# A change to a kernel

A Trainium2 kernel in raw Bass. Each change is traced through the code before it is run; then its result is given, and at the end why.

## The inputs

From the reference program:

~~~python
kernel_name = 'mk_gnn_ffn_d1_gnn_r8_0ffe34'
~~~

The reference program's inputs, by name, type and shape:

~~~text
x: float32 [6250, 256]
src: int32 [100000]
dst: int32 [100000]
L0_gnn_W: float32 [256, 256]
L0_gnn_att_src: float32 [8, 32]
L0_gnn_att_dst: float32 [8, 32]
L0_gnn_bias: float32 [256]
L0_gnn_ln_scale: float32 [256]
L0_gnn_ln_bias: float32 [256]
L0_ffn_W_gat: float32 [256, 16]
L0_ffn_att_src: float32 [4, 4]
L0_ffn_att_dst: float32 [4, 4]
L0_ffn_b_gat: float32 [16]
L0_ffn_ln_gamma: float32 [16]
L0_ffn_ln_beta: float32 [16]
L0_ffn_W1: float32 [4, 256, 512]
L0_ffn_b1: float32 [4, 512]
L0_ffn_W2: float32 [4, 512, 256]
L0_ffn_b2: float32 [4, 256]
L0_ffn_edge_index: int32 [2, 131072]
~~~

## The kernel

This version passes the check below. Parts that the changes do not touch are left out, as marked.

~~~python
import concourse.bass as bass
from concourse import mybir
from contextlib import ExitStack
N = 6250
T = 49
NP = T * 128
D = 256
BLK = 128
CH = 4
NSL = 4
CG = 8
HB = 512
HW = 576
SPREAD = 16.0
PRE2 = 24
class Tick:
    def __init__(self, sem):
        self.sem, self.n = sem, 0
    def one(self):
        self.n += 1
        return self.sem, 1
    def now(self):
        return self.sem, self.n
class Graph:
    pass
def build(nc, x_d, src_d, dst_d, W_d, as_d, ad_d, bias_d, lns_d, lnb_d, Wg_d, gas_d, gad_d, bg_d, gam_d, bet_d,
          W1_d, b1_d, W2_d, b2_d, ei_d, out_d):
    f32, i32, u32, i16, u16, f16, b16 = (mybir.dt.float32, mybir.dt.int32, mybir.dt.uint32, mybir.dt.int16, mybir.dt.uint16,
                                          mybir.dt.float16, mybir.dt.bfloat16)
    ALU = mybir.AluOpType
    ACT = mybir.ActivationFunctionType
    X = mybir.AxisListType.X
    ctx = ExitStack()
    with ctx:
        def sb(name, shape, dt=f32):
            return ctx.enter_context(nc.sbuf_tensor(name, shape, dt))
        def pb(name, shape, dt=f32):
            return ctx.enter_context(nc.psum_tensor(name, shape, dt))
        def sem(name):
            return ctx.enter_context(nc.semaphore(name))
        def sems(names):
            return [sem(n) for n in names.split()]
        flags = sb("flags", [1, 16], i32)
        g1, g2 = Graph(), Graph()
        g1.n, g1.E, g1.J, g1.H, g1.C = 1, 100000, 782, 8, 32
        g2.n, g2.E, g2.J, g2.H, g2.C = 2, 131072, 1024, 4, 4
        for q in (g1, g2):
# ... lines 48 to 54 left out
            q.table = nc.dram_tensor(f"table{q.n}", (NP, q.P), f32).ap()
            q.asrc = nc.dram_tensor(f"asrc{q.n}", (NP, q.H), f32).ap()
            q.tm_d = nc.dram_tensor(f"tm{q.n}", (2 * q.K * 128,), i16).ap()
# ... lines 58 to 65 left out
        J1, K1, NC1 = g1.J, g1.K, g1.NCH
        J2, K2, NC2, W2 = g2.J, g2.K, g2.NCH, g2.W
        NG1 = NC1 // CG
        SECT = list(range(52, NC2 // W2, 2)) + [NC2 // W2]
        NSEC = len(SECT) - 1
        idx1f = sb("idx1", [128, 1664])
        g1.idx = idx1f[:, 0:NC1].bitcast(u32)
        g2.idx = sb("idx2", [128, NC2], u32)
        slots1 = nc.dram_tensor("slots1", (NC1 * BLK, 2), i32).ap()
        rowS_d = nc.dram_tensor("rowS", (J1, BLK), i32).ap()
        rowD_d = nc.dram_tensor("rowD", (J1, BLK), i32).ap()
        Y_d = nc.dram_tensor("Y", (25, 4, 128, 2 * D), f32).ap()
# ... lines 78 to 127 left out
        DR = Sall[:, 2048:3072].bitcast(f16).rearrange("p (s n) -> p s n", s=2)
# ... lines 129 to 138 left out
        dlT_d = nc.dram_tensor("dlT1", (K1 * 128, 128), f16).ap()
# ... lines 140 to 157 left out
        def tmp(i, dt, n=1024):
            ap = big[:, i * 1024:i * 1024 + n]
            return ap.bitcast(dt) if dt != f32 else ap
        def xtmp(i, dt, n=1024):
            ap = x_f[:, i * 1024:i * 1024 + n]
            return ap.bitcast(dt) if dt != f32 else ap
        src1, dst1, nxt1 = tmp(0, i32, 782), tmp(1, i32, 782), tmp(2, i32, 782)
        bI1, bF1, sc1 = tmp(3, i32, J1), tmp(4, f32, J1), tmp(5, f32, J1)
# ... lines 166 to 168 left out
        NV = 12
        half, sgn = small4[:, 0:64], small4[:, 64:128]
        NB = 8
        src2, dst2 = g2.idx[:, 0:1024].bitcast(i32), xtmp(0, i32)
        bF2 = x_f[:, 1024:1536].bitcast(f16)
        msk = [x_f[:, 1536 + 512 * n:2048 + 512 * n].bitcast(f16) for n in range(3)]
# ... lines 175 to 185 left out
        CT = [x_f[:, 7680 + 64 * n:7744 + 64 * n].bitcast(f16) for n in range(2)]
# ... lines 187 to 196 left out
        def turn_at(k):
            return 5 * k + 2
        def column(j):
            return j // HB * HB + j % 16 * (HB // 16) + j % HB // 16
        def hot_at(g):
            return 5 * (g // 4) + g % 4 + 3
        def hot_bank(g):
            return pbank[7 if g < HB // 4 + 2 else 5]
        W1s = early[:, 0:2048].rearrange("p (w k f) -> p w k f", w=2, k=2)
        W2s = early[:, 2048:4096].rearrange("p (w f d) -> p w f d", w=2, f=4)
        Gt2 = [z.rearrange("p (c r) -> p c r", r=g2.P) for z in (g1.dl[:, 0:512], g1.tab[:, 0:512], early[:, 4096:4608])]
        Mb = [z.bitcast(b16).rearrange("p (c w r) -> p c w r", w=3, c=W2) for z in (g1.tmf[:, 0:960], iota16[:, 128:1088])]
        S2 = Sall[:, 0:2048].bitcast(b16).rearrange("p (s c n) -> p s c n", s=2, c=W2)
        DR2 = Sall[:, 2048:3072].bitcast(f16).rearrange("p (s n) -> p s n", s=2)
        ST2 = STb[:, :].bitcast(b16).rearrange("p (s c n) -> p s c n", s=2, c=8)
        dlT2 = STb[:, 448:1024].bitcast(f16).rearrange("p (k n) -> p k n", n=128)
        dlT2_d = nc.dram_tensor("dlT2", (K2 * 128, 128), f16).ap()
# ... lines 214 to 219 left out
        NYB = len(Yb)
        groups = [(4 * i, 4) for i in range(12)] + [(48, 1)]
        blk = [(ei, gi) for ei in range(4) for gi in range(13)]
        Yr = [z.rearrange("p (e t d) -> p e t d", e=4, t=2) for z in
              [big[:, 2048 * n:2048 * n + 2048] for n in range(6)] +
              [early[:, 2048 * n:2048 * n + 2048] for n in range(2)] +
              [Gb[:, :, :, :].rearrange("p s c r -> p (s c r)")[:, 2048 * n:2048 * n + 2048] for n in range(2)]]
        NY = len(Yr)
        pe_pairs = list(range(1, 24, 3))
        pe_tiles = [(n, j) for n in pe_pairs for j in range(2)]
        out_a = [("diag", 0), ("diag", 1)]
        for q in range(len(pe_tiles)):
            out_a += [("evac", q)] + ([("diag", q + 2)] if q + 2 < len(pe_tiles) else [])
        out_at = {op: n + 4 for n, op in enumerate(out_a)}
        diag = g2.idx[:, 0:1024].bitcast(f32).rearrange("p (s e n) -> p s e n", s=2, e=4)
        def outs(n):
            return min(8 * (n + 1 - len([k for k in pe_pairs if k <= n])), 4 * (T - len(pe_tiles)))
        def wait_read(e, n):
            if n in pe_pairs:
                e.wait_ge(p_dn, len(downs) + pe_tiles.index((n, 1)) + 1)
            else:
                e.wait_ge(v_out, outs(n))
        l_e1, l_e2, l_w, l_row, l_blk, p_tm, s_map1, s_map2, p_hot = sems("l_e1 l_e2 l_w l_row l_blk p_tm s_map1 s_map2 p_hot")
        l_h = sems("l_h0 l_h1 l_h2 l_h3")
        s_c, s_v, s_stage, s_cnt, p_tot, s_pair, s_flag, s_fold = sems(
            "s_c s_v s_stage s_cnt p_tot s_pair s_flag s_fold")
        a_rs, s_mv, s_nb, a_xn, p_tr, v_xT, p_ft, a_hc, v_tw = sems("a_rs s_mv s_nb a_xn p_tr v_xT p_ft a_hc v_tw")
        s_bF1 = sem("s_bF1")
        s_pk, p_pk, s_map, p_map, s_ready, s_tab = sems("s_pk p_pk s_map p_map s_ready s_tab")
        l_fu, l_su, l_ru, l_tmu, l_tmlu, s_fu, s_pu, s_tu = sems("l_fu l_su l_ru l_tmu l_tmlu s_fu s_pu s_tu")
        l_ta, l_tg = sems("l_ta1 l_ta2"), sems("l_tg1 l_tg2")
        xs = {n: sem("x_" + n) for n in ("v", "p", "z", "m", "go_p", "end_p")}
        l_g = sems("l_g0 l_g1 l_g2")
        l_d1, s_dlT, v_oT, p_tp, a_w32, p_ad, v_z, a_ex, v_msg, p_sum, v_add = sems(
            "l_d1 s_dlT v_oT p_tp a_w32 p_ad v_z a_ex v_msg p_sum v_add")
        l_dr = sems("l_dr0 l_dr1")
        s_bF, v_mk, p_mk, s_dg, p_tot2, s_tm2, s_tails, s_base, p_ps, v_pk = sems(
            "s_bF v_mk p_mk s_dg p_tot2 s_tm2 s_tails s_base p_ps v_pk")
        s_lane, v_bv, a_av, p_pl, s_idx2 = sems("s_lane v_bv a_av p_pl s_idx2")
        l_x2 = sems("l_x2_0 l_x2_1 l_x2_2 l_x2_3 l_x2_4")
        s_xz, v_mid, a_mid, p_mid, g_mid, s_g, s_b3 = sems("s_xz v_mid a_mid p_mid g_mid s_g s_b3")
        s_self, a_self, s_start2 = sems("s_self a_self s_start2")
        names2 = "v_st v_oh a_tw p_ad v_z a_ex v_ms p_sm v_wh v_ad"
        main2 = dict(zip(names2.split(), sems(" ".join(n + "2" for n in names2.split()))))
        tail2 = dict(zip(names2.split(), sems(" ".join(n + "z" for n in names2.split()))))
        main2["l_g"], tail2["l_g"] = sems("l_gg0 l_gg1 l_gg2"), sems("l_gz0 l_gz1 l_gz2")
        main2["l_dr"], tail2["l_dr"] = sems("l_dq0 l_dq1"), sems("l_dz0 l_dz1")
        p_d2, a_d2, l_d2 = sems("p_d2 a_d2 l_d2")
        l_w1, l_y = sems("l_w10 l_w11"), sems("l_y0 l_y1 l_y2")
        p_up, a_gel, p_dn, v_y = sems("p_up a_gel p_dn v_y")
        s_sc, a_sc, v_out, l_o = sems("s_sc a_sc v_out l_o")
        l_yr = sems("l_yr0 l_yr1 l_yr2 l_yr3 l_yr4 l_yr5")
        l_y2 = l_yr + l_x2[0:4]
        DONE2 = SECT[0] * W2
        map1_bank = ((5, 6), (7, 4))
        def sort_order():
            yield 2000, [("keys",)]
            for b in range(T):
                yield 500, [("cmask", b)]
            for n in range(4):
                yield 3000, [("offsets", n)]
            yield 6000, [("map",)]
            yield 4000, [("tails",)]
            for w in range(2):
                yield 1500, [("row", w)]
            for b in range(T + 1):
                yield 2000, ([("pmask", b)] if b < T else []) + ([("pick", b - 1)] if b else [])
            for n in range(7):
                yield 4500, [("fields", n)]
            for n in range(9):
                yield 3300, [("codes", n)]
            yield 3000, [("lanes",)]
            for j in range(2 * HB + 8):
                ops = [("place", j - 8)] if j >= 8 else []
                if j < 2 * HB:
# ... lines 295 to 313 left out
        def sort_at(n):
            return sort_slots[n] if n < len(sort_slots) else []
        def ffn_order():
            def up(bi):
                for f in range(4):
                    if groups[blk[bi][1]][1] == 4:
                        yield [("up", bi, f, 0)]
                        yield [("up", bi, f, 1)]
                    else:
                        yield [("up", bi, f, 0), ("up", bi, f, 1)]
            def down(bi):
                for j in range(groups[blk[bi][1]][1]):
                    yield [("down", bi, j)]
# ... lines 327 to 342 left out
        def ffn_at(n):
            return [op for s in ffn_steps[taken[n]:taken[n + 1]] for op in s]
# ... lines 345 to 357 left out
        def sp_tile_map(sp, q, made, value, lt, ll):
            sp.wait_ge(made, value)
            for w in range(2):
                for k in range(q.K):
                    sp.dma_start(q.tm_d[(w * q.K + k) * 128:(w * q.K + k + 1) * 128].rearrange("(p o) -> p o", o=1),
                                 tci[:, w, k:k + 1]).then_inc(lt, 16)
            sp.wait_ge(lt, 16 * 2 * q.K)
            sp.dma_start(q.tm, q.tm_d.rearrange("(a n) -> a n", a=1)).then_inc(ll, 16)
# ... lines 366 to 390 left out
        def sp_rows2(sp, m, n, base):
            r = n - 2 * base
            if r >= 2:
                sp.wait_ge(m["v_st"], r - 1)
            sp.dma_start(DR2[:, n % 2, :], dlT2_d[8 * n:8 * n + 8, :].rearrange("c n -> (c n)").partition_broadcast(128)).then_inc(
                m["l_dr"][n % 2], 16)
        def sp_edges2(sp, m, lo, hi, base, fill):
            nf = 0
            sp_rows2(sp, m, 2 * lo, base)
            sp_rows2(sp, m, 2 * lo + 1, base)
            for i in range(lo, hi + 2):
                for u in range(4):
                    if u in (1, 2) and i + 1 < hi:
# ... lines 404 to 429 left out
        def sync_program(sp):
            sp.wait_ge(s_stage, 3)
            for buf, ap, o in ((src1, src_d, 0), (dst1, dst_d, 0), (nxt1, dst_d, 1)):
                n = g1.E - 127 * J1 - o
                for lo, hi in ((0, 112), (112, 127)):
                    sp.dma_start(buf[lo:hi, :], ap[o + lo * J1:o + hi * J1].rearrange("(p j) -> p j", j=J1)).then_inc(l_e1, 16)
                sp.dma_start(buf[127:128, 0:n], ap[o + 127 * J1:g1.E].rearrange("(p j) -> p j", p=1)).then_inc(l_e1, 16)
            for k in range(2):
                sp.dma_start(x_sb[:, 12 * k:12 * k + 12, :], xv[:, 12 * k:12 * k + 12, :]).then_inc(l_x2[k], 16)
# ... lines 439 to 498 left out
            sp.load([reg], flags[0:1, 4:5])
            sp_edges2(sp, main2, 0, SECT[0], 0, True)
            with sp.If_ne(reg, 0):
                sp.wait_ge(main2["v_ad"], DONE2)
                sp_edges2(sp, tail2, SECT[0], SECT[1], SECT[0], False)
                for n in range(1, NSEC):
                    sp.load([rn], flags[0:1, 4 + n:5 + n])
                    with sp.If_ne(rn, 0):
                        sp_edges2(sp, tail2, SECT[n], SECT[n + 1], SECT[0], False)
            sp.free_register(rn)
            sp.free_register(reg)
# ... lines 510 to 512 left out
            def yload(n):
                k = 1 if n == 24 else 2
                if n >= NY:
                    wait_read(sp, n - NY)
                sp.dma_start(Yr[n % NY][:, :, 0:k, :].rearrange("p e t d -> p e (t d)"),
                             Y_d[n, :, :, 0:k * D].rearrange("e p c -> p e c")).then_inc(l_y2[n % NY], 16)
# ... lines 519 to 525 left out
                if n < 24:
                    sp.dma_start(out_d[n * 256:n * 256 + 256, :].rearrange("(t p) d -> p t d", p=128),
                                 x_sb[:, 2 * n:2 * n + 2, :]).then_inc(l_o, 16)
                else:
                    sp.dma_start(out_d[48 * 128:N, :], x_sb[0:N - 48 * 128, 48, :]).then_inc(l_o, 16)
                if n + NY < 25:
                    yload(n + NY)
            sp.wait_ge(l_o, 16 * 25)
        def sp_true_peaks(sp, q, flagged, ready):
            reg = sp.alloc_register(f"sp_peak{q.n}")
            sp.wait_ge(s_flag, flagged)
            sp.load([reg], flags[0:1, q.n:q.n + 1])
            with sp.If_ne(reg, 0):
                sp.wait_ge(s_ready, ready)
                sp.dma_start(q.asrc.rearrange("(t p) h -> p t h", p=128), asall[:, :, 0:q.H]).then_inc(l_ta[q.n - 1], 16)
            sp.free_register(reg)
        def g_true_peaks(g, q, flagged, ready):
            reg = g.alloc_register(f"g_peak{q.n}")
            rows = (x_f[:, 1024:] if q.n == 1 else early)[:, 0:q.NCH * q.H].rearrange("p (c h) -> p c h", h=q.H)
            g.wait_ge(s_flag, flagged)
            g.load([reg], flags[0:1, q.n:q.n + 1])
            with g.If_ne(reg, 0):
                g.wait_ge(s_ready, ready)
                g.wait_ge(l_ta[q.n - 1], 16)
                for c in range(q.NCH):
                    g.indirect_dma_start(out=rows[:, c, :], out_offset=None, in_=q.asrc,
                                         in_offset=bass.IndirectOffsetOnAxis(ap=q.idx[:, c:c + 1], axis=0)).then_inc(
                        l_tg[q.n - 1], 16)
            g.free_register(reg)
        def g_edges2(g, m, lo, hi, base):
            for i in range(lo, hi):
                s, r = i % 3, i - base
                if m is main2 and i == 2:
                    g_true_peaks(g, g2, 3, 2)
                    g.wait_ge(s_tab, 2)
                    g.wait_ge(s_start2, 1)
                if r >= 3:
                    g.wait_ge(m["v_ms"], 6 * (r - 2))
                for k in range(W2):
                    c = i * W2 + k
                    g.indirect_dma_start(out=Gt2[s][:, k, :], out_offset=None, in_=g2.table,
                                         in_offset=bass.IndirectOffsetOnAxis(ap=g2.idx[:, c:c + 1], axis=0)).then_inc(m["l_g"][s], 16)
        def pool_program(g):
            imp = dict(allow_small_or_imprecise_dtypes=True)
            g.iota(iota[:, :], [[1, 128]], base=0, channel_multiplier=0, **imp).then_inc(s_c, 1)
            g.iota(pidx[:, :], [[128, 9]], base=0, channel_multiplier=1, **imp).then_inc(s_c, 1)
            g.iota(iota16[:, :], [[1, NC2]], base=0, channel_multiplier=0, **imp).then_inc(s_c, 1)
            g.memset(ones[:, :], 1.0).then_inc(s_c, 1)
            g.memset(epsc[:, :], 1e-5).then_inc(s_c, 1)
            g.memset(ones16[:, :], 1.0).then_inc(s_c, 1)
            g.wait_ge(s_c, 6)
            for out, op in ((ident, ALU.is_equal), (tri, ALU.is_gt), (ident16, ALU.is_equal)):
                g.affine_select(out=out[:, :], in_=ones[:, :], compare_op=op, fill=0.0, base=0, pattern=[[1, 128]],
                                channel_multiplier=-1).then_inc(s_c, 1)
            g.affine_select(out=rmask[:, :], in_=ones[:, 0:1], compare_op=ALU.is_gt, fill=0.0, base=N - 48 * 128,
                            pattern=[[0, 1]], channel_multiplier=-1).then_inc(s_c, 1)
            g.tensor_scalar(half, iota[:, 0:64], -0.5, None, ALU.add).then_inc(s_c, 1)
            g.wait_ge(l_row, 32)
            g.wait_ge(s_pair, 1)
            for k in range(K1):
                for rb, rd in ((R1S, rowS_d), (R1D, rowD_d)):
                    g.indirect_dma_start(out=rb[:, k, :], out_offset=None, in_=rd,
                                         in_offset=bass.IndirectOffsetOnAxis(ap=pairu[:, k:k + 1], axis=0)).then_inc(l_blk, 16)
            reg = g.alloc_register("g_flag0")
            g.wait_ge(s_flag, 1)
            g.load([reg], flags[0:1, 0:1])
            with g.If_ne(reg, 0):
                payu = tmp(8, i32, 2 * 832).rearrange("p (n w) -> p n w", w=2)
                g.wait_ge(s_pu, 1)
                g.wait_ge(l_fu, 16)
                for j in range(J1):
                    g.indirect_dma_start(out=slots1, out_offset=bass.IndirectOffsetOnAxis(ap=bI1.bitcast(u32)[:, j:j + 1], axis=0),
                                         in_=payu[:, j, :], in_offset=None, bounds_check=BLK * NC1 - 1,
                                         oob_is_err=False).then_inc(l_su, 16)
            g.free_register(reg)
            gb = Tick(s_b3)
            g.wait_ge(l_w, 16 * 15)
            for out, row in ((bias3, biasB), (lnb3, lnbB)):
                rest = row
                for n in range(3):
                    g.tensor_copy(b3part, rest).then_inc(*gb.one())
                    g.wait_ge(*gb.now())
                    g.tensor_scalar(out if n == 0 else b3row, b3part, ident[:, n:n + 1], None, ALU.mult).then_inc(*gb.one())
                    if n < 2:
                        g.tensor_tensor(b3rest, rest, b3part, ALU.subtract).then_inc(*gb.one())
                    g.wait_ge(*gb.now())
                    if n:
                        g.tensor_tensor(out, out, b3row, ALU.add).then_inc(*gb.one())
                        g.wait_ge(*gb.now())
                    rest = b3rest
            g.wait_ge(s_map, 3)
            for k in range(4):
                g.wait_ge(l_h[k], 16 * (13 if k == 0 else 12))
            for i in range(NG1):
                if i == 3:
                    g_true_peaks(g, g1, 2, 1)
                for k in range(CG):
                    c = i * CG + k
                    if i >= 3 and k % 4 == 0:
                        g.wait_ge(p_sum, ((i - 3) * CG + k + 4) // 2)
                    g.indirect_dma_start(out=G1[i % 3][:, k, :], out_offset=None, in_=g1.table,
                                         in_offset=bass.IndirectOffsetOnAxis(ap=g1.idx[:, c:c + 1], axis=0)).then_inc(l_g[i % 3], 16)
            gc = Tick(s_g)
            g.wait_ge(s_xz, 2)
            for kind, n in mid_g:
                if kind == "n":
                    uh = acc1[:, n, 0:256].rearrange("p (h c) -> p h c", c=32)
                    g.tensor_tensor(uh, uh, rec1[:, n, :].unsqueeze(2).broadcast_to([128, 8, 32]), ALU.mult).then_inc(g_mid, 1)
                    continue
                mv, rs, last = (mv2, rs2, "ag") if kind == "p2" else (mv3, rs3, "g3")
                o = slice(GL[n], GE[n] + 1)
                t, h = ((junk[:, o], off[:, o]) if kind == "p2" else (junk[:, T + GL[n]:T + GE[n] + 1], dd[:, o]))
                g.wait_ge(v_mid, v_at[(last, GE[n])])
                g.tensor_scalar(t, mv[:, o, 1], 1e-5, None, ALU.add).then_inc(*gc.one())
                g.wait_ge(*gc.now())
                g.tensor_scalar(rs[:, o].bitcast(i32), t.bitcast(i32), -0.5, 1597463007.0, ALU.mult, ALU.add).then_inc(*gc.one())
                g.tensor_scalar(h, t, -0.5, None, ALU.mult).then_inc(*gc.one())
                g.wait_ge(*gc.now())
                for step in range(3):
                    g.tensor_tensor(t, rs[:, o], rs[:, o], ALU.mult).then_inc(*gc.one())
                    g.wait_ge(*gc.now())
                    g.tensor_tensor(t, t, h, ALU.mult).then_inc(*gc.one())
                    g.wait_ge(*gc.now())
                    g.tensor_scalar(t, t, 1.5, None, ALU.add).then_inc(*gc.one())
                    g.wait_ge(*gc.now())
                    if step < 2 or kind == "p3":
                        g.tensor_tensor(rs[:, o], rs[:, o], t, ALU.mult).then_inc(*gc.one())
                        g.wait_ge(*gc.now())
                    else:
                        g.tensor_tensor(rs[:, o], rs[:, o], t, ALU.mult).then_inc(g_mid, 1)
                if kind == "p3":
# ... lines 657 to 663 left out
            g.load([reg], flags[0:1, 4:5])
            g_edges2(g, main2, 0, SECT[0], 0)
            with g.If_ne(reg, 0):
                g.wait_ge(main2["v_ad"], DONE2)
                g_edges2(g, tail2, SECT[0], SECT[1], SECT[0])
                for n in range(1, NSEC):
                    g.load([rn], flags[0:1, 4 + n:5 + n])
                    with g.If_ne(rn, 0):
                        g_edges2(g, tail2, SECT[n], SECT[n + 1], SECT[0])
            g.free_register(rn)
            g.free_register(reg)
        def a_features(a, q, i, m, rs, nb):
            if i < T:
                if m >= 2:
                    a.wait_ge(p_tr, m - 1)
                a.activation(xn[:, i % 2, :], x_sb[:, i, :], ACT.Identity, scale=rs[:, i:i + 1], bias=nb[:, i:i + 1]).then_inc(a_xn, 1)
            if 0 <= i - 2 < T:
                m2 = m - 2
                a.wait_ge(p_ft, m2 + 1)
                if m2 >= 4:
                    a.wait_ge(l_h[m2 % 4], 16 * (m2 // 4))
                a.copy(hrow[m2 % 4], pbank[2 + m2 % 2][:, 0:q.R]).then_inc(a_hc, 1)
        def a_sort(a, op):
            if op[0] == "turn":
                k = op[1]
                a.wait_ge(p_hot, turn_at(k))
                a.copy(CT[k % 2], hot_bank(4 * k)[:, 0:128]).then_inc(a_av, 1)
            if op[0] == "hot":
                g = op[1]
                a.wait_ge(p_hot, hot_at(g))
                if g >= 4:
                    a.wait_ge(p_pl, 4 * (g - 3))
                a.activation(Av[g % 4], hot_bank(g)[:, :], ACT.Relu).then_inc(a_av, 1)
        def a_ffn(a, op):
            if op[0] == "up" and op[3] == 1:
                _, bi, f, _ = op
                ei, gi = blk[bi]
                n, nt, b = 4 * bi + f, groups[gi][1], 5 + (4 * bi + f) % 2
                a.wait_ge(p_up, n + 1)
                if bi >= 2:
                    a.wait_ge(p_dn, last_down[bi - 2] + 1)
                a.activation(hh[:, bi % 2, f, 0:nt * 128], pbank[b][:, 0:nt * 128], ACT.Gelu,
                             bias=b1c[:, ei, f:f + 1]).then_inc(a_gel, 1)
        def a_edges2(a, m, lo, hi, base, fill, tag):
            regs = [a.alloc_register(f"acr{tag}_{k}") for k in range(W2)]
            nf = 0
            def tables(i, u):
                r = i - base
                if u == 0:
                    a.load(regs, g2.tm[0:1, i * W2:i * W2 + W2])
                    if r >= 2:
                        a.wait_ge(m["p_ad"], 4 * (r - 2) + 4)
                for k in range(u * CH, u * CH + CH):
                    t = a.copy(tabw[:, i % 2, 24 * k:24 * k + 24],
                               tab3f[:, bass.ds(a.snap(regs[k], min_val=0, max_val=T * 24), 24)])
                t.then_inc(m["a_tw"], 1)
            for u in range(4):
                tables(lo, u)
            for i in range(lo, hi + 2):
                for u in range(4):
                    if u == 0 and lo <= i - 1 < hi:
                        r = i - 1 - base
                        a.wait_ge(m["v_z"], 4 * r + 4)
# ... lines 727 to 736 left out
        def scalar_program(a):
# ... lines 738 to 813 left out
            a.load([reg], flags[0:1, 4:5])
            a_edges2(a, main2, 0, SECT[0], 0, True, "b")
            with a.If_ne(reg, 0):
                a.wait_ge(main2["v_ad"], DONE2)
                a_edges2(a, tail2, SECT[0], SECT[1], SECT[0], False, "z0")
                for n in range(1, NSEC):
                    a.load([rn], flags[0:1, 4 + n:5 + n])
                    with a.If_ne(rn, 0):
                        a_edges2(a, tail2, SECT[n], SECT[n + 1], SECT[0], False, f"z{n}")
            a.free_register(rn)
            a.free_register(reg)
# ... lines 825 to 852 left out
        GE = [7, 15, 23, 31, 39, 45, 48]
        LASTG = len(GE) - 1
        GL = [0] + [e + 1 for e in GE[:-1]]
        def group_of(i):
            return next(g for g, e in enumerate(GE) if i <= e)
# ... lines 858 to 912 left out
        def mid_A(i):
            return pbank[5 + i % 2][:, 0:256]
        def mid_B(i):
            return pbank[(7, 4)[i % 2]][:, 0:256]
        def mid_F(g):
            return pbank[2 + g % 2][:, 0:24 * (GE[g] - GL[g] + 1)].rearrange("p (t c) -> p t c", c=24)
        def p_features(pe, q, Wx, i, m):
            M = q.F + 2 * q.H
# ... lines 921 to 938 left out
        def p_map_row(pe, q, made, value, banks):
            pe.wait_ge(made, value)
            for k in range(q.K):
                t = pe.matmul(pbank[banks[k // 4]][0:1, 128 * (k % 4):128 * (k % 4) + 128], tcn[:, k:k + 1], ident[:, :],
                              start=True, stop=True)
            t.then_inc(p_tm, 1)
        def p_peaks(pe, q, n):
            H = q.H
            pe.wait_ge(s_pk, 2 * n + 1)
            pe.transpose(pbank[4][0:2 * H, 0:128], small[:, 0:2 * H], ident[:, :]).then_inc(p_pk, 1)
            pe.wait_ge(s_pk, 2 * n + 2)
            pe.matmul(pbank[4][:, 128:128 + 2 * H], ones[0:2 * H, :], small[0:2 * H, 0:2 * H], start=True, stop=True).then_inc(p_pk, 1)
        def peak_views(q):
            H = q.H
            return (Sb[:, 0, 1, 0:1], Sb[:, 0, 1, 8:8 + H],
                    (x_f[:, 1024:] if q.n == 1 else early)[:, 0:q.NCH * H].rearrange("p (c h) -> p c h", h=H), Sb[:, 1, 0, :],
                    Sb[:, 2:4, :, :].rearrange("p s c n -> p (s c n)")[:, 0:H * 128].rearrange("p (h n) -> p h n", n=128))
        def p_true_peaks(pe, q, flagged, ready):
            H = q.H
# ... lines 958 to 972 left out
        def p_sort(pe, op):
# ... lines 974 to 1017 left out
            if op[0] == "place":
                j = op[1]
                n, w = j % NB, j // HB
                A = Av[j // 4 % 4][:, j % 4 * 128:j % 4 * 128 + 128]
# ... lines 1022 to 1026 left out
        def p_ffn(pe, op):
# ... lines 1028 to 1041 left out
            if op[0] == "down":
# ... lines 1043 to 1052 left out
                t.then_inc(p_dn, 1)
        def p_edges2(pe, m, lo, hi, base, fill):
            nf = 0
            def lookups(n):
                i, u = divmod(n, 4)
                r = i - base
                pe.wait_ge(m["a_tw"], n - 4 * base + 1)
                pe.wait_ge(m["v_st"], 2 * r + u // 2 + 1)
                if r >= 2:
                    pe.wait_ge(m["v_z"], 4 * (r - 2) + 1)
                for k in range(u * CH, u * CH + CH):
                    t = pe.matmul(pbank[i % 2][:, 24 * k:24 * k + 24], ST2[:, k // 8, k % 8, :], tabw[:, i % 2, 24 * k:24 * k + 24],
                                  start=True, stop=True)
                t.then_inc(m["p_ad"], 1)
            for i in range(lo, hi + 2):
                for u in range(4):
                    for k in range(CH):
                        c = (i - 2) * W2 + u * CH + k
                        if c >= lo * W2:
                            rc = c - base * W2
                            if u == 0 and k == 0:
                                pe.wait_ge(m["v_ms"], 6 * (i - 2 - base) + 6)
# ... lines 1075 to 1087 left out
        def tensor_program(pe):
# ... lines 1089 to 1108 left out
            for i in range(NG1 + 2):
# ... lines 1110 to 1116 left out
                for k in range(CG):
# ... lines 1118 to 1130 left out
                    if k == 4 and i < NG1:
# ... lines 1132 to 1138 left out
                        for n in range(CG):
                            t = pe.matmul(pbank[1][:, n * 48:n * 48 + 48], ST1[:, i % 2, n, :],
                                          tab31s[:, bass.ds(pe.snap(regs[n // 2], min_val=0, max_val=T * 16), 16), :], start=True, stop=True)
                        t.then_inc(p_ad, 1)
                    for op in sort_at(i * CG + k):
# ... lines 1144 to 1192 left out
            pe.load([reg], flags[0:1, 4:5])
            p_edges2(pe, main2, 0, SECT[0], 0, True)
            with pe.If_ne(reg, 0):
                pe.wait_ge(main2["v_ad"], DONE2)
                p_edges2(pe, tail2, SECT[0], SECT[1], SECT[0], False)
                for n in range(1, NSEC):
                    pe.load([rn], flags[0:1, 4 + n:5 + n])
                    with pe.If_ne(rn, 0):
                        p_edges2(pe, tail2, SECT[n], SECT[n + 1], SECT[0], False)
            pe.free_register(rn)
            pe.free_register(reg)
# ... lines 1204 to 1212 left out
        def vector_program(v):
            c = Tick(s_v)
            def pair_block(out, in_, add):
                v.tensor_scalar(nchi[:, :], in_, float(add), None, ALU.add).then_inc(*c.one())
                v.wait_ge(*c.now())
                v.tensor_scalar(nchi[:, :], nchi[:, :], 7, 2046, ALU.logical_shift_right, ALU.bitwise_and).then_inc(*c.one())
                v.wait_ge(*c.now())
                v.tensor_copy(out, nchi[:, :]).then_inc(*c.one())
                v.wait_ge(*c.now())
            def prefix(cum, n):
                v.tensor_tensor_scan(cum, ones[:, 0:T], n, 0.0, ALU.mult, ALU.add).then_inc(*c.one())
                v.wait_ge(*c.now())
            def padded_chunks(cum):
                pair_block(nch[:, :], tot[:, :], 255)
                prefix(cum, nch[:, :])
            def offsets(cum):
                v.tensor_tensor(off[:, :], cum, nch[:, :], ALU.subtract).then_inc(*c.one())
                v.wait_ge(*c.now())
                v.tensor_scalar(off[:, :], off[:, :], 128.0, -1.0, ALU.mult, ALU.add).then_inc(*c.one())
                v.wait_ge(*c.now())
                v.tensor_tensor(off[:, :], off[:, :], pre[:, :], ALU.add).then_inc(*c.one())
                v.wait_ge(*c.now())
# ... lines 1235 to 1312 left out
            for n in range(2):
                for h, k0 in enumerate((0, 4)):
                    cols = min(NC1 - k0 * 128, 512)
                    v.wait_ge(p_map, 2 * n + h + 1)
                    v.tensor_copy((g1.idx if n == 0 else g1.dl[:, :])[:, k0 * 128:k0 * 128 + cols],
                                  pbank[map1_bank[n][h]][:, 0:cols]).then_inc(s_map, 1)
            v.wait_ge(s_map, 5)
# ... lines 1320 to 1324 left out
            regs = [v.alloc_register(f"dvr_{k}") for k in range(2 * PG)]
            def add(n):
                i, k = divmod(n, PG)
                rg = PG * (i % 2)
                if k == 0:
                    v.load(regs[rg:rg + PG], g1.tm[0:1, 2 * n:2 * n + CG:2])
                if n == 0:
                    v.wait_ge(a_rs, T + 2 - NV + 11)
                v.wait_ge(p_sum, n + 1)
                if n:
                    v.wait_ge(v_add, n)
                o = big[:, bass.ds(v.snap(regs[rg + k], min_val=0, max_val=T * g1.R), g1.R)]
                v.tensor_tensor(o, o, sbank[n % 3][:, 0:g1.R], ALU.add).then_inc(v_add, 1)
            def terms(e):
                v.wait_ge(p_ad, e + 1)
                if e:
                    v.wait_ge(v_z, 4 * e)
                v.tensor_reduce(adt[:, :, :], pbank[1][:, 0:CG * 48].rearrange("p (c w h) -> p c h w", w=3, h=16), X,
                                ALU.add).then_inc(v_z, 1)
            def rows(i):
                s = i % 2
                v.wait_ge(l_dr[s], 16 * (i // 2 + 1))
                if i >= 2:
                    v.wait_ge(p_tp, i - 1)
                v.tensor_scalar(ST1[:, s, :, :].rearrange("p c n -> p (c n)"), DR[:, s, :], pidx[:, 0:1], None,
                                ALU.is_equal).then_inc(v_oT, 1)
            def score(e):
                s = e % 2
                ar, zt = z1c[:, s, :, :], z1b[:, s, :, :]
                v.wait_ge(l_g[e % 3], 16 * CG * (e // 3 + 1))
                v.wait_ge(v_z, 4 * e + 1)
                v.tensor_tensor(ar, G1[e % 3][:, :, 256:264], adt[:, :, 0:8], ALU.add).then_inc(v_z, 1)
                v.wait_ge(v_z, 4 * e + 2)
                v.scalar_tensor_tensor(ar, ar, 0.2, ar, ALU.mult, ALU.max).then_inc(v_z, 1)
                v.wait_ge(v_z, 4 * e + 3)
                if e >= 2:
                    v.wait_ge(a_ex, e - 1)
                v.tensor_tensor(zt, ar, adt[:, :, 8:16], ALU.subtract).then_inc(v_z, 1)
            def messages(e, h):
                o = slice(2 * h, 2 * h + 2)
                hv = G1[e % 3][:, o, 0:256].rearrange("p c (h k) -> p c h k", k=32)
                if h == 0:
                    v.wait_ge(a_ex, e + 1)
                v.tensor_tensor(hv, hv, G1[e % 3][:, o, 256:264].unsqueeze(3).broadcast_to([128, 2, 8, 32]), ALU.mult).then_inc(v_msg, 1)
            v.wait_ge(s_tab, 1)
            v.wait_ge(s_ready, 1)
            v.wait_ge(s_map1, 4)
            for i in range(NG1 + 2):
                for k in range(CG):
                    if k % 2 == 1 and (i - 2) * CG + k >= 3:
                        add((i - 2) * PG + k // 2 - 1)
                    if 1 <= i <= NG1:
                        if k == 0:
                            terms(i - 1)
                        if k == 2:
                            score(i - 1)
                        if k >= 4:
                            messages(i - 1, k - 4)
                    if k == 1 and i < NG1:
# ... lines 1384 to 1484 left out
            v.load([reg], flags[0:1, 4:5])
            v_edges2(v, main2, 0, SECT[0], 0, True, "b")
            with v.If_ne(reg, 0):
                v.wait_ge(main2["v_ad"], DONE2)
                for n in range(NSEC):
                    def section():
                        v_edges2(v, tail2, SECT[n], SECT[n + 1], SECT[0], False, f"z{n}")
                        v.wait_ge(tail2["v_ad"], (SECT[n + 1] - SECT[0]) * W2)
                    if n == 0:
                        section()
# ... lines 1495 to 1499 left out
            v.free_register(reg)
            v.wait_ge(main2["v_ad"], DONE2)
            def bc16(ap):
                return ap.unsqueeze(1).broadcast_to([128, T, 16])
            def col(ap, n):
                return ap.unsqueeze(2).broadcast_to([128, T, n])
            def heads(ap):
                return ap.rearrange("p t (h c) -> p t h c", c=4)
            r1, m1, ct = late_r1, late_m1, late_ct
            v.tensor_scalar(r1, acc2[:, 0:T, 16:20], 1e-16, None, ALU.add).then_inc(*c.one())
# ... lines 1510 to 1573 left out
        def v_map_row(v, q, made, value, banks, w):
            v.wait_ge(p_tm, value)
            for n, bank in enumerate(banks):
                m = min(512, 128 * q.K - 512 * n)
                o = w * 128 * q.K + 512 * n
                v.tensor_scalar(q.tmf[0:1, o:o + m], pbank[bank][0:1, 0:m], float(2 * q.H if w else q.AR), None,
                                ALU.mult).then_inc(made, 1)
# ... lines 1581 to 1625 left out
        def v_index1(v, c, step):
# ... lines 1627 to 1650 left out
            if step == 10:
                v.tensor_scalar(sF, sF, float(N), None, ALU.add).then_inc(s_map, 1)
        def rstd(v, c, mv, rs, nb, lo, hi, n):
            v.wait_ge(a_rs, n)
            v.reciprocal(rs[:, lo:hi], rs[:, lo:hi]).then_inc(*c.one())
            v.wait_ge(*c.now())
            v.scalar_tensor_tensor(nb[:, lo:hi], mv[:, lo:hi, 0], -1.0, rs[:, lo:hi], ALU.mult, ALU.mult).then_inc(s_nb, 1)
        def v_unsorted(v, c, pair_block, prefix, padded_chunks, offsets, tile_counts):
            reg = v.alloc_register("v_flag0")
# ... lines 1660 to 1698 left out
        def shift_table(v, c, q, n):
            H = q.H
# ... lines 1701 to 1721 left out
        def finish_shift(v, c, q):
            H = q.H
# ... lines 1724 to 1741 left out
        def v_true_peaks(v, q, own):
            H = q.H
# ... lines 1744 to 1750 left out
            with v.If_ne(reg, 0):
# ... lines 1752 to 1760 left out
                with v.Fori(0, q.NCH) as i:
                    iv = v.snap(i, min_val=0, max_val=q.NCH - 1)
                    v.tensor_copy(xr, rows[:, bass.ds(iv, 1), :].rearrange("p c h -> p (c h)")).then_inc(xs["v"], 1)
                    v.tensor_copy(xd, q.dl[:, bass.ds(iv, 1)]).then_inc(xs["v"], 1)
                    v.wait_ge(xs["v"], 2)
                    v.tensor_scalar(Z, iota[:, :], xd, None, ALU.is_equal).then_inc(xs["v"], 1)
# ... lines 1767 to 1775 left out
                    v.wait_ge(xs["z"], H // 4)
                    v.load([rt], q.tm[0:1, bass.ds(iv + q.K * 128, 1)])
                    o = q.tab[:, bass.ds(v.snap(rt, min_val=0, max_val=T * 2 * H) + H, H)]
                    v.tensor_tensor(o, o, red, ALU.max).then_inc(xs["m"], 1)
                    v.wait_ge(xs["m"], 1)
# ... lines 1781 to 1786 left out
        def v_sort(v, c, op, tile_counts):
# ... lines 1788 to 1867 left out
            if op[0] == "tails":
                for n, gi in enumerate(SECT[:-1]):
                    v.tensor_scalar(flags[0:1, 4 + n:5 + n], g2.cum[0:1, 2 * T - 1:2 * T], float(W2 * gi), None, ALU.is_gt).then_inc(
                        s_tails, 1)
            if op[0] == "pick":
# ... lines 1873 to 1960 left out
            if op == ("fields", 6):
                v.memset(g2.idx[:, :], 0).then_inc(*c.one())
                v.memset(g2.dl[:, :], 512.0).then_inc(*c.one())
                v.memset(g2.dl16[:, :], 512.0).then_inc(*c.one())
# ... lines 1965 to 1971 left out
            if op[0] == "decode":
                w, step = op[1], op[2]
                R, E, M, L, A, Q = (t.bitcast(i32) for t in dcd)
# ... lines 1975 to 2010 left out
                if step == 3:
                    if w == 0:
                        o = slice(0, HW)
                    else:
                        reg = v.alloc_register("v_half")
                        v.load([reg], flags[0:1, 15:16])
                        o = bass.ds(v.snap(reg, min_val=0, max_val=NC2 - HW), HW)
                        v.free_register(reg)
                    v.tensor_tensor(Lf, Lf, Af, ALU.add).then_inc(*c.one())
                    v.wait_ge(*c.now())
                    v.tensor_scalar(g2.idx[:, o], Mf, -75.0, 0.0, ALU.add, ALU.max).then_inc(*c.one())
                    v.tensor_copy(g2.dl[:, o], Lf).then_inc(*c.one())
                    v.tensor_copy(g2.dl16[:, o], Lf).then_inc(s_idx2, 1)
# ... lines 2024 to 2027 left out
        def v_ffn(v, op):
            if op[0] == "down":
                _, bi, j = op
                ei = blk[bi][0]
                n = downs[(bi, j)]
                sl = slot_of[n] % NYB
                v.wait_ge(p_dn, n + 1)
                if slot_of[n] >= NYB:
                    v.wait_ge(l_y[sl], 16 * (slot_of[n] // NYB))
                v.tensor_tensor(Yb[sl][:, j % 2, :], pbank[(4, 7)[n % 2]][:, 0:D], b2B[:, ei, :], ALU.add).then_inc(v_y, 1)
        def v_edges2(v, m, lo, hi, base, fill, tag):
            regs = [v.alloc_register(f"dvr{tag}_{k}") for k in range(8)]
            nf = 0
            def onehot(n):
                i, u = divmod(n, 4)
                r = n - 4 * base
                if r >= 8:
                    v.wait_ge(m["p_sm"], (r - 8) * CH + CH)
                v.tensor_tensor(S2[:, i % 2, u * CH:u * CH + CH, :], iota16[:, 0:128].unsqueeze(1).broadcast_to([128, CH, 128]),
                                g2.dl16[:, n * CH:n * CH + CH].unsqueeze(2).broadcast_to([128, CH, 128]),
                                ALU.is_equal).then_inc(m["v_oh"], 1)
            def rows(i, h):
                r = 2 * (i - base) + h
                v.wait_ge(m["l_dr"][h], 16 * (i - base + 1))
                if r >= 2:
                    v.wait_ge(m["p_ad"], 2 * (r - 2) + 2)
                v.tensor_scalar(ST2[:, h, :, :].rearrange("p c n -> p (c n)"), DR2[:, h, :], pidx[:, 0:1], None,
                                ALU.is_equal).then_inc(m["v_st"], 1)
            def score(i):
                r, G, z = i - base, Gt2[i % 3], z2[i % 2]
                v.wait_ge(m["p_ad"], 4 * r + 4)
                v.tensor_reduce(ad2, pbank[i % 2][:, 0:W2 * 24].rearrange("p (c w h) -> p c h w", w=3, h=8), X, ALU.add).then_inc(m["v_z"], 1)
                v.wait_ge(m["v_z"], 4 * r + 1)
                v.wait_ge(m["l_g"][i % 3], 16 * W2 * (len([k for k in range(base, i + 1) if k % 3 == i % 3])))
                if r >= 2:
                    v.wait_ge(m["a_ex"], r - 1)
                v.tensor_tensor(z, G[:, :, 16:20], ad2[:, :, 0:4], ALU.add).then_inc(m["v_z"], 1)
                v.wait_ge(m["v_z"], 4 * r + 2)
                v.scalar_tensor_tensor(z, z, 0.2, z, ALU.mult, ALU.max).then_inc(m["v_z"], 1)
                v.wait_ge(m["v_z"], 4 * r + 3)
                v.tensor_tensor(z, z, ad2[:, :, 4:8], ALU.subtract).then_inc(m["v_z"], 1)
            def messages(i):
                r, G = i - base, Gt2[i % 3]
                hv = G[:, :, 0:16].rearrange("p c (h k) -> p c h k", k=4)
                G = G[:, :, 0:20]
                parts = [Mb[i % 2][:, :, w, :] for w in range(3)]
                v.wait_ge(m["a_ex"], r + 1)
                v.tensor_tensor(hv, hv, G[:, :, 16:20].unsqueeze(3).broadcast_to([128, W2, 4, 4]), ALU.mult).then_inc(m["v_ms"], 1)
                v.wait_ge(m["v_ms"], 6 * r + 1)
                if r >= 2:
                    v.wait_ge(m["p_sm"], W2 * (r - 1))
                v.tensor_copy(parts[0], G).then_inc(m["v_ms"], 1)
                v.wait_ge(m["v_ms"], 6 * r + 2)
                v.tensor_tensor(G, G, parts[0], ALU.subtract).then_inc(m["v_ms"], 1)
                v.wait_ge(m["v_ms"], 6 * r + 3)
                v.tensor_copy(parts[1], G).then_inc(m["v_ms"], 1)
                v.wait_ge(m["v_ms"], 6 * r + 4)
                v.tensor_tensor(G, G, parts[1], ALU.subtract).then_inc(m["v_ms"], 1)
                v.wait_ge(m["v_ms"], 6 * r + 5)
                v.tensor_copy(parts[2], G).then_inc(m["v_ms"], 1)
            def whole(n):
                v.wait_ge(m["p_sm"], 8 * (n - 2 * base) + 8)
                v.tensor_reduce(sums2[n % 2], pbank[2 + n % 2][:, 0:480].rearrange("p (c w r) -> p c r w", w=3, r=20), X,
                                ALU.add).then_inc(m["v_wh"], 1)
            def add(c):
                rc = c - base * W2
                rg = 4 * (c // CH % 2)
                if c % CH == 0:
                    v.load(regs[rg:rg + 4], g2.tm[0:1, c:c + CH])
                if rc % 8 == 0:
                    v.wait_ge(m["v_wh"], rc // 8 + 1)
                if rc:
                    v.wait_ge(m["v_ad"], rc)
                o = acc2f[:, bass.ds(v.snap(regs[rg + c % CH], min_val=0, max_val=T * g2.AR), 20)]
                v.tensor_tensor(o, o, sums2[c // 8 % 2][:, c % 8, :], ALU.add).then_inc(m["v_ad"], 1)
            v.wait_ge(s_map2, 6)
            for i in range(lo, hi + 2):
                if lo <= i - 2:
                    messages(i - 2)
                for u in range(4):
                    if i < hi and u < 2:
                        rows(i, u)
                    if u == 0 and lo <= i - 1 < hi:
                        score(i - 1)
                    if lo <= i - 1 < hi:
                        onehot(4 * (i - 1) + u)
                    for k in range(CH):
                        n = (i - 2) * W2 + u * CH + k
                        if n - 8 >= lo * W2:
                            if n % 8 == 0:
                                whole(n // 8 - 1)
# ... lines 2119 to 2123 left out
            whole(hi * 2 - 1)
            for n in range(hi * W2 - 8, hi * W2):
                add(n)
            for r in regs:
# ... lines 2128 to 2131 left out
        def _(e):
            sync_program(e)
        @block.scalar
        def _(e):
            scalar_program(e)
        @block.vector
        def _(e):
            vector_program(e)
        @block.tensor
        def _(e):
            tensor_program(e)
        @block.gpsimd
        def _(e):
            pool_program(e)
_INS = ['x', 'src', 'dst', 'L0_gnn_W', 'L0_gnn_att_src', 'L0_gnn_att_dst', 'L0_gnn_bias', 'L0_gnn_ln_scale',
        'L0_gnn_ln_bias', 'L0_ffn_W_gat', 'L0_ffn_att_src', 'L0_ffn_att_dst', 'L0_ffn_b_gat', 'L0_ffn_ln_gamma',
        'L0_ffn_ln_beta', 'L0_ffn_W1', 'L0_ffn_b1', 'L0_ffn_W2', 'L0_ffn_b2', 'L0_ffn_edge_index']
def kernel(**inputs):
# ... lines 2150 to 2155 left out
    for name in _INS:
        a = _np.ascontiguousarray(inputs[name])
        arrays[f"in_{name}_dram"] = a
        args.append(nc.dram_tensor(f"in_{name}_dram", a.shape, _mybir.dt.from_np(a.dtype), kind="ExternalInput").ap())
    args.append(nc.dram_tensor("out_0_dram", (N, D), _mybir.dt.float32, kind="ExternalOutput").ap())
# ... lines 2161 to 2164 left out
~~~

## The check

Each version is built for the chip and then run in the instruction-level simulator with its race detector on. The run must end, and the outputs must be finite and agree with the reference within bounds. A version can fail by a data race, a semaphore race, a deadlock, NaN or inf, wrong values, a read of memory that it has not written, or a refusal by the build. The simulator fills memory that was never written with NaN and refuses most reads of bytes that still belong to an earlier tile. The race detector takes semaphore waits and drains, with what follows from them, as order. Queue order serves between TensorE's matmuls and transposes, except in the row-tile case below; on another engine it does not order a compute instruction's write after an earlier compute instruction's read, whatever the distance. It also counts as data races, when nothing orders them, two engines on one PSUM bank and 32-partition quadrant, reads included; two matmuls from different row tiles of one tiling mode into one bank and quadrant; and two Pool instructions in which different Q7 cores both read or both write the same 16 partitions, the cores being counted from each operand's start partition. A wait on an engine's compute instruction covers its earlier compute instructions. Most reads of SBUF or PSUM bytes last written under another tensor's name are refused, padding included.

## Change 1, to the kernel above

~~~diff
--- before.py
+++ after.py
@@ -13,6 +13,7 @@
 HW = 576
 SPREAD = 16.0
 PRE2 = 24
+FLIGHT = 2
 class Tick:
     def __init__(self, sem):
         self.sem, self.n = sem, 0
@@ -552,6 +553,13 @@
                                          in_offset=bass.IndirectOffsetOnAxis(ap=q.idx[:, c:c + 1], axis=0)).then_inc(
                         l_tg[q.n - 1], 16)
             g.free_register(reg)
+        def landed1(g, c):
+            i, k = divmod(c, CG)
+            g.wait_ge(l_g[i % 3], 16 * (i // 3 * CG + k + 1))
+        def landed2(g, m, c, base):
+            i, k = divmod(c, W2)
+            before = len([n for n in range(base, i) if n % 3 == i % 3])
+            g.wait_ge(m["l_g"][i % 3], 16 * (before * W2 + k + 1))
         def g_edges2(g, m, lo, hi, base):
             for i in range(lo, hi):
                 s, r = i % 3, i - base
@@ -563,6 +571,8 @@
                     g.wait_ge(m["v_ms"], 6 * (r - 2))
                 for k in range(W2):
                     c = i * W2 + k
+                    if c - FLIGHT >= lo * W2:
+                        landed2(g, m, c - FLIGHT, base)
                     g.indirect_dma_start(out=Gt2[s][:, k, :], out_offset=None, in_=g2.table,
                                          in_offset=bass.IndirectOffsetOnAxis(ap=g2.idx[:, c:c + 1], axis=0)).then_inc(m["l_g"][s], 16)
         def pool_program(g):
@@ -623,6 +633,8 @@
                     c = i * CG + k
                     if i >= 3 and k % 4 == 0:
                         g.wait_ge(p_sum, ((i - 3) * CG + k + 4) // 2)
+                    if c >= FLIGHT:
+                        landed1(g, c - FLIGHT)
                     g.indirect_dma_start(out=G1[i % 3][:, k, :], out_offset=None, in_=g1.table,
                                          in_offset=bass.IndirectOffsetOnAxis(ap=g1.idx[:, c:c + 1], axis=0)).then_inc(l_g[i % 3], 16)
             gc = Tick(s_g)
~~~

### Trace

1. The hunks, in order.
- `FLIGHT = 2`: a new constant.
- `landed1`, `landed2`: helpers that issue a GpSimd `wait_ge` on `l_g[i % 3]` or `m["l_g"][i % 3]`.
- `g_edges2`: `landed2(g, m, c - FLIGHT, base)` before each gather into `Gt2[s][:, k, :]`, once `c - FLIGHT >= lo * W2`.
- `pool_program`: `landed1(g, c - FLIGHT)` before each gather into `G1[i % 3][:, k, :]`, for `c >= 2`.
No buffer, bank, shape or increment changes. Only waits are added.

2. Who increments `l_g`? The line is `indirect_dma_start(out=G1[i % 3][:, k, :], ...).then_inc(l_g[i % 3], 16)`. With CG = 8, each group adds 128 to one semaphore. The vector engine waits in `score` with `v.wait_ge(l_g[e % 3], 16 * CG * (e // 3 + 1))`, that is 128, 256 and so on, always a whole group.

3. `landed1` by hand.
- c=0, c=1: no wait. Both gathers are issued on `l_g0`.
- c=2: `landed1(g, 0)`, i=0, k=0, wait `l_g0 >= 16`. Gathers 0 and 1 are issued; the reachable total is 32.
- c=3: wait `l_g0 >= 32`, with gathers 0, 1, 2 issued, total 48.
- c=8: `landed1(6)`, `l_g0 >= 112`, with eight issued, total 128.
- c=9: `landed1(7)`, `l_g0 >= 128`, the full count.
- c=10: `landed1(8)`, i=1, k=0, `l_g1 >= 16`, with gathers 8 and 9 issued.
- c=26: `landed1(24)`, i=3, `l_g0 >= 16 * (8 + 0 + 1) = 144`, with 24 and 25 issued, total 160.
- Last trip: c = NG1*8 - 1 waits for k=5 of the last group while k=6 is also issued.

4. Can any of these waits stay unmet? Every value in step 3 is at most the total of gathers already issued by the same engine, and those gathers depend on nothing later. The existing `g.wait_ge(p_sum, ...)` stands before the new wait and is unchanged. `landed1` cannot hang.

5. Can different increments meet the wait? At c=2, gather 1 was issued with no wait after gather 0, so both are in flight on `l_g0` when `l_g0 >= 16` is tested. The Trainium skill, "DMA: Bandwidth & Descriptors", states that an SWDGE transfer posts +1 from each of 16 engines, which finish independently. It warns that with two DMAs in flight on one semaphore, the later one's early completions can fill the count before the earlier has landed. It also states that issuing from one queue does not order two DMAs. So 16 can be gather 0 alone, gather 1 alone, or a mix. Nothing between `landed1(g, 0)` and the two gathers separates them. The suspicion follows through to a semaphore race on `l_g0` at value 16. The same holds for k=0..6 of every group but the last, whose waits end at k=5; only k=7 waits for a full count.

6. `landed2` by hand. The definition of `q.W` is left out; `range(u * CH, u * CH + CH)` over four u with CH = 4, and `pbank[i % 2][:, 0:W2 * 24]`, fit W2 = 16. For main2, lo = base = 0.
- c=2: before=0, wait `l_gg0 >= 16`, gathers 0 and 1 in flight.
- c=17: `landed2(15)`, `l_gg0 >= 256`, the full count, equal to the vector wait `16 * W2 * 1`.
- c=50: `landed2(48)`, i=3, before=1, `l_gg0 >= 16 * 17 = 272`, issued total 288.
- tail2, base=52, lo=54, c=866: `landed2(864)`, i=54, `54 % 3 = 0`; before counts 52 and 53, residues 1 and 2, so 0; wait `l_gz0 >= 16`, reachable.
All values are reachable, and the partial ones carry the ambiguity of step 5.

7. Are the new waits skipped on some path? The `landed1` loop lies outside every `g.If_ne`, under `for i in range(NG1)`, after `g.wait_ge(l_h[k], ...)`. It runs on every input. The tail2 calls are conditional, but come later.

8. Is any data access left less ordered? No wait is removed. `score` still waits for whole groups before reading `G1` and `Gt2`, and `p_sum` and `v_ms` still guard the overwrites. No reader relies on the partial counts, so the values would be unchanged. `wait_ge` with constant values brings no new operand for the build to refuse.

9. Weighing. No deadlock, no data race and no build refusal follows from the printed lines. The first fault met is the wait `l_g0 >= 16` at c=2 in `pool_program`, where gathers 0 and 1 are both outstanding on one semaphore; this structure is present on every schedule. The like wait on `l_gg0` comes later. The expected failure is a semaphore race on `l_g0`.

Verdict before the run: it fails with a semaphore race (chance of passing: 7 in 100).

### Result

The version failed with a semaphore race.

~~~text
SemaphoreRace: Pool (I-62817) waits for semaphore $155 l_g0 >= 16, which can be met by Pool (I-62811) (incremented it to 16) and also by Pool (I-62814) (incremented it to 32): on hardware the wait may pass after either.
~~~

## Trying a fix

Step 5 found this fault. Pool's wait `l_g0 >= 16` is `landed1(g, 0)` at c=2; I-62811 and I-62814, incrementing to 16 and 32, match gathers 0 and 1, both outstanding there. A repair must wait only for everything issued on the semaphore; step 6 places the same slip in `landed2`, mended too.

~~~diff
--- before.py
+++ after.py
@@ -572,6 +572,6 @@
                 for k in range(W2):
                     c = i * W2 + k
-                    if c - FLIGHT >= lo * W2:
-                        landed2(g, m, c - FLIGHT, base)
+                    if c > lo * W2 and c % FLIGHT == 0:
+                        landed2(g, m, c - 1, base)
                     g.indirect_dma_start(out=Gt2[s][:, k, :], out_offset=None, in_=g2.table,
                                          in_offset=bass.IndirectOffsetOnAxis(ap=g2.idx[:, c:c + 1], axis=0)).then_inc(m["l_g"][s], 16)
@@ -634,6 +634,6 @@
                     if i >= 3 and k % 4 == 0:
                         g.wait_ge(p_sum, ((i - 3) * CG + k + 4) // 2)
-                    if c >= FLIGHT:
-                        landed1(g, c - FLIGHT)
+                    if c > 0 and c % FLIGHT == 0:
+                        landed1(g, c - 1)
                     g.indirect_dma_start(out=G1[i % 3][:, k, :], out_offset=None, in_=g1.table,
                                          in_offset=bass.IndirectOffsetOnAxis(ap=g1.idx[:, c:c + 1], axis=0)).then_inc(l_g[i % 3], 16)
~~~

Gathers now go in pairs. At c=2 the wait is `l_g0 >= 32`, the sum of both gathers issued; at c=8 it is 128. Every later increment is issued behind the wait. CG = 8 and a likely W2 = 16 are even, so no pair straddles two semaphores. Reader waits and totals stay unchanged, and no semaphore is added. The cap of two holds within each gather loop, though the window no longer slides. The main risk is a hidden dependency in left-out lines. Chance of passing: 92 in 100.

The patched version passed the check.

The pass bears out the cause and the mended waits; nothing was run on a chip. The patch cures the race but adds more order than needed: at c=2 it also waits for gather 1, giving up the sliding window. The cause's "must wait only for everything issued on the semaphore" is too strong: an issued increment may stay uncounted where it is ordered after the counted ones. One semaphore per in-flight slot would keep the sliding window. Evenness rests on `q.W`, left out. Between tail sections two pairs can still be in flight.

## Why change 1 failed

The message reports a case of this rule: a wait for at least a count of DMA increments races when an increment that it did not count is ordered neither after the wait nor after the increments that it counted. The Trainium skill, "DMA: Bandwidth & Descriptors", agrees. Before the change the printed waits took whole groups, `16 * CG * (e // 3 + 1)`, and `p_sum` held back the next group on that semaphore. In the printed code no reader relies on the partial counts, so on a chip the data stay guarded and only the throttle is loose (not run).

The trace in hindsight. The forecast before the run was right, and step 5 decided it. Step 6 rested on the left-out `q.W`, inferring W2 = 16 from the printed loops. Step 8's statement that no reader relies on partial counts covers the printed lines only. The message confirms that the build was accepted and that `l_g0` was reported first. The like fault on `l_gg0` was not reported; the patched version mends its wait too. Whether the failing version would hang later was not run, but the patched version ran to its end.

To carry over. When a wait is added on a DMA semaphore that several transfers increment, check that no transfer beyond those it counts can be issued on that semaphore before the counted ones have landed. To bound transfers in flight, give each in-flight slot its own semaphore, or issue them in batches and wait for the full count of all issued before the next batch.
